# Loading the first batch's context in two DMA pieces, with its PE transposes split to match

A Trainium2 kernel in raw Bass, reviewed for correctness before it was run.

## The reference

~~~python
import numpy as np
import jax
import jax.numpy as jnp
def _softmax(x, axis=-1):
    return jax.nn.softmax(x, axis=axis)
def _gelu(x):
    return jax.nn.gelu(x, approximate=True)
def _silu(x):
    return jax.nn.silu(x)
def _sigmoid(x):
    return jax.nn.sigmoid(x)
def _layernorm(x, axis=-1, eps=1e-05):
    m = jnp.mean(x, axis=axis, keepdims=True)
    v = jnp.var(x, axis=axis, keepdims=True)
    return (x - m) / jnp.sqrt(v + eps)
def _scatter_add(tgt, idx, src, axis=0):
    return tgt.at[idx].add(src)
def _segment_sum(src, seg, n):
    return jax.ops.segment_sum(src, seg, n)
kernel_name = 'mk_xattn_seq_d1_seqx_r8_ee3dc8'
def setup_inputs(seed: int=0):
    np.random.seed(seed)
    _w = jnp.asarray
    def _rec_inputs():
        import jax
        import jax.numpy as jnp
        _rk = jax.random.key(seed)
        x = -0.0005207 + 1.001 * jax.random.normal(jax.random.fold_in(_rk, 1), (2, 256, 256), jnp.float32)
        _lenS = 256 - jax.random.randint(jax.random.fold_in(_rk, 7), (2,), 0, max(1, 256 // 4) + 1, jnp.int32)
        _lenS2 = 512 - jax.random.randint(jax.random.fold_in(_rk, 8), (2,), 0, max(1, 512 // 4) + 1, jnp.int32)
        _ctx_2048P = jax.random.normal(jax.random.fold_in(_rk, 11), (2, 16, 256), jnp.float32)
        _ctx_2048c = jax.random.dirichlet(jax.random.fold_in(_rk, 511), 0.3 * jnp.ones((16,), jnp.float32), (2, 512))
        _ctx_2048t = jnp.einsum('bsk,bkd->bsd', _ctx_2048c, _ctx_2048P)
        _ctx_2048t = _ctx_2048t * jax.lax.rsqrt(jnp.mean(jnp.square(_ctx_2048t)) + 1e-12) * 0.953939
        ctx_2048 = 2.81802e-05 + 1.00001 * (_ctx_2048t + 0.3 * jax.random.normal(jax.random.fold_in(_rk, 611), (2, 512, 256), jnp.float32))
        return (x, ctx_2048)
    x, ctx_2048 = _rec_inputs()
    def _L0_xattn_setup():
        import jax, jax.numpy as jnp
        import numpy as np
        B, Q, S1, S2 = (4, 32, 256, 256)
        D, H, K, F = (256, 16, 128, 1024)
        LN_EPS = 1e-05
        def _layer_norm(x, scale, offset):
            mu = jnp.mean(x, axis=-1, keepdims=True)
            var = jnp.var(x, axis=-1, keepdims=True)
            return (x - mu) * jax.lax.rsqrt(var + LN_EPS) * scale + offset
        def _cross_attention(q_in, kv_in, wq, bq, wk, bk, wv, bv, wo, bo, bias_k, bias_v):
            b, q_len, _ = q_in.shape
            t = kv_in.shape[1]
            qh = (q_in @ wq + bq).reshape(b, q_len, H, K)
            kh = (kv_in @ wk + bk).reshape(b, t, H, K)
            vh = (kv_in @ wv + bv).reshape(b, t, H, K)
            kh = jnp.concatenate([kh, jnp.broadcast_to(bias_k, (b, 1, H, K))], axis=1)
            vh = jnp.concatenate([vh, jnp.broadcast_to(bias_v, (b, 1, H, K))], axis=1)
            scale = jnp.sqrt(jnp.asarray(K, q_in.dtype))
            logits = jnp.einsum('bqhk,bthk->bhqt', qh, kh) / scale
            weights = jax.nn.softmax(logits, axis=-1)
            ctx = jnp.einsum('bhqt,bthk->bqhk', weights, vh).reshape(b, q_len, H * K)
            return ctx @ wo + bo
        def _forward(x, xf_1, xf_2, ln1_scale, ln1_offset, wq1, bq1, wk1, bk1, wv1, bv1, wo1, bo1, bias_k1, bias_v1, ln2_scale, ln2_offset, wq2, bq2, wk2, bk2, wv2, bv2, wo2, bo2, bias_k2, bias_v2, ln_mlp_scale, ln_mlp_offset, w_fc1, b_fc1, w_fc2, b_fc2):
            res = x
            h = _layer_norm(x, ln1_scale, ln1_offset)
            x = res + _cross_attention(h, xf_1, wq1, bq1, wk1, bk1, wv1, bv1, wo1, bo1, bias_k1, bias_v1)
            res = x
            h = _layer_norm(x, ln2_scale, ln2_offset)
            x = res + _cross_attention(h, xf_2, wq2, bq2, wk2, bk2, wv2, bv2, wo2, bo2, bias_k2, bias_v2)
            h = _layer_norm(x, ln_mlp_scale, ln_mlp_offset)
            h = jax.nn.gelu(h @ w_fc1 + b_fc1, approximate=False) @ w_fc2 + b_fc2
            return x + h
        key = jax.random.key(seed)
        ks = iter(jax.random.split(key, 64))
        def rn(shape, s=0.02):
            return jax.random.normal(next(ks), shape, jnp.float32) * s
        inp = {'x': rn((B, Q, D), 1.0), 'xf_1': rn((B, S1, D), 1.0), 'xf_2': rn((B, S2, D), 1.0)}
        for i in (1, 2):
            inp[f'ln{i}_scale'] = jnp.ones((D,), jnp.float32)
            inp[f'ln{i}_offset'] = jnp.zeros((D,), jnp.float32)
            inp[f'wq{i}'] = rn((D, H * K))
            inp[f'bq{i}'] = jnp.zeros((H * K,), jnp.float32)
            inp[f'wk{i}'] = rn((D, H * K))
            inp[f'bk{i}'] = jnp.zeros((H * K,), jnp.float32)
            inp[f'wv{i}'] = rn((D, H * K))
            inp[f'bv{i}'] = jnp.zeros((H * K,), jnp.float32)
            inp[f'wo{i}'] = rn((H * K, D))
            inp[f'bo{i}'] = jnp.zeros((D,), jnp.float32)
            inp[f'bias_k{i}'] = rn((1, 1, H, K))
            inp[f'bias_v{i}'] = rn((1, 1, H, K))
        inp['ln_mlp_scale'] = jnp.ones((D,), jnp.float32)
        inp['ln_mlp_offset'] = jnp.zeros((D,), jnp.float32)
        inp['w_fc1'] = rn((D, F))
        inp['b_fc1'] = jnp.zeros((F,), jnp.float32)
        inp['w_fc2'] = rn((F, D))
        inp['b_fc2'] = jnp.zeros((D,), jnp.float32)
        return inp
    _L0_xattn_all = _L0_xattn_setup()
    _L0_xattn_in = {k: v for k, v in _L0_xattn_all.items() if k in ('ln1_scale', 'ln1_offset', 'wq1', 'bq1', 'wk1', 'bk1', 'wv1', 'bv1', 'wo1', 'bo1', 'bias_k1', 'bias_v1', 'ln2_scale', 'ln2_offset', 'wq2', 'bq2', 'wk2', 'bk2', 'wv2', 'bv2', 'wo2', 'bo2', 'bias_k2', 'bias_v2', 'ln_mlp_scale', 'ln_mlp_offset', 'w_fc1', 'b_fc1', 'w_fc2', 'b_fc2')}
    del _L0_xattn_all
    return {'x': x, 'ctx_2048': ctx_2048, 'L0_xattn_ln1_scale': _L0_xattn_in['ln1_scale'], 'L0_xattn_ln1_offset': _L0_xattn_in['ln1_offset'], 'L0_xattn_wq1': _L0_xattn_in['wq1'], 'L0_xattn_bq1': _L0_xattn_in['bq1'], 'L0_xattn_wk1': _L0_xattn_in['wk1'], 'L0_xattn_bk1': _L0_xattn_in['bk1'], 'L0_xattn_wv1': _L0_xattn_in['wv1'], 'L0_xattn_bv1': _L0_xattn_in['bv1'], 'L0_xattn_wo1': _L0_xattn_in['wo1'], 'L0_xattn_bo1': _L0_xattn_in['bo1'], 'L0_xattn_bias_k1': _L0_xattn_in['bias_k1'], 'L0_xattn_bias_v1': _L0_xattn_in['bias_v1'], 'L0_xattn_ln2_scale': _L0_xattn_in['ln2_scale'], 'L0_xattn_ln2_offset': _L0_xattn_in['ln2_offset'], 'L0_xattn_wq2': _L0_xattn_in['wq2'], 'L0_xattn_bq2': _L0_xattn_in['bq2'], 'L0_xattn_wk2': _L0_xattn_in['wk2'], 'L0_xattn_bk2': _L0_xattn_in['bk2'], 'L0_xattn_wv2': _L0_xattn_in['wv2'], 'L0_xattn_bv2': _L0_xattn_in['bv2'], 'L0_xattn_wo2': _L0_xattn_in['wo2'], 'L0_xattn_bo2': _L0_xattn_in['bo2'], 'L0_xattn_bias_k2': _L0_xattn_in['bias_k2'], 'L0_xattn_bias_v2': _L0_xattn_in['bias_v2'], 'L0_xattn_ln_mlp_scale': _L0_xattn_in['ln_mlp_scale'], 'L0_xattn_ln_mlp_offset': _L0_xattn_in['ln_mlp_offset'], 'L0_xattn_w_fc1': _L0_xattn_in['w_fc1'], 'L0_xattn_b_fc1': _L0_xattn_in['b_fc1'], 'L0_xattn_w_fc2': _L0_xattn_in['w_fc2'], 'L0_xattn_b_fc2': _L0_xattn_in['b_fc2']}
def reference(x, ctx_2048, L0_xattn_ln1_scale, L0_xattn_ln1_offset, L0_xattn_wq1, L0_xattn_bq1, L0_xattn_wk1, L0_xattn_bk1, L0_xattn_wv1, L0_xattn_bv1, L0_xattn_wo1, L0_xattn_bo1, L0_xattn_bias_k1, L0_xattn_bias_v1, L0_xattn_ln2_scale, L0_xattn_ln2_offset, L0_xattn_wq2, L0_xattn_bq2, L0_xattn_wk2, L0_xattn_bk2, L0_xattn_wv2, L0_xattn_bv2, L0_xattn_wo2, L0_xattn_bo2, L0_xattn_bias_k2, L0_xattn_bias_v2, L0_xattn_ln_mlp_scale, L0_xattn_ln_mlp_offset, L0_xattn_w_fc1, L0_xattn_b_fc1, L0_xattn_w_fc2, L0_xattn_b_fc2):
    import jax
    import jax.numpy as jnp
    def _L0_xattn_ref(x, xf_1, xf_2, ln1_scale, ln1_offset, wq1, bq1, wk1, bk1, wv1, bv1, wo1, bo1, bias_k1, bias_v1, ln2_scale, ln2_offset, wq2, bq2, wk2, bk2, wv2, bv2, wo2, bo2, bias_k2, bias_v2, ln_mlp_scale, ln_mlp_offset, w_fc1, b_fc1, w_fc2, b_fc2):
        import jax, jax.numpy as jnp
        import numpy as np
        B, Q, S1, S2 = (4, 32, 256, 256)
        D, H, K, F = (256, 16, 128, 1024)
        LN_EPS = 1e-05
        def _layer_norm(x, scale, offset):
            mu = jnp.mean(x, axis=-1, keepdims=True)
            var = jnp.var(x, axis=-1, keepdims=True)
            return (x - mu) * jax.lax.rsqrt(var + LN_EPS) * scale + offset
        def _cross_attention(q_in, kv_in, wq, bq, wk, bk, wv, bv, wo, bo, bias_k, bias_v):
            b, q_len, _ = q_in.shape
            t = kv_in.shape[1]
            qh = (q_in @ wq + bq).reshape(b, q_len, H, K)
            kh = (kv_in @ wk + bk).reshape(b, t, H, K)
            vh = (kv_in @ wv + bv).reshape(b, t, H, K)
            kh = jnp.concatenate([kh, jnp.broadcast_to(bias_k, (b, 1, H, K))], axis=1)
            vh = jnp.concatenate([vh, jnp.broadcast_to(bias_v, (b, 1, H, K))], axis=1)
            scale = jnp.sqrt(jnp.asarray(K, q_in.dtype))
            logits = jnp.einsum('bqhk,bthk->bhqt', qh, kh) / scale
            weights = jax.nn.softmax(logits, axis=-1)
            ctx = jnp.einsum('bhqt,bthk->bqhk', weights, vh).reshape(b, q_len, H * K)
            return ctx @ wo + bo
        def _forward(x, xf_1, xf_2, ln1_scale, ln1_offset, wq1, bq1, wk1, bk1, wv1, bv1, wo1, bo1, bias_k1, bias_v1, ln2_scale, ln2_offset, wq2, bq2, wk2, bk2, wv2, bv2, wo2, bo2, bias_k2, bias_v2, ln_mlp_scale, ln_mlp_offset, w_fc1, b_fc1, w_fc2, b_fc2):
            res = x
            h = _layer_norm(x, ln1_scale, ln1_offset)
            x = res + _cross_attention(h, xf_1, wq1, bq1, wk1, bk1, wv1, bv1, wo1, bo1, bias_k1, bias_v1)
            res = x
            h = _layer_norm(x, ln2_scale, ln2_offset)
            x = res + _cross_attention(h, xf_2, wq2, bq2, wk2, bk2, wv2, bv2, wo2, bo2, bias_k2, bias_v2)
            h = _layer_norm(x, ln_mlp_scale, ln_mlp_offset)
            h = jax.nn.gelu(h @ w_fc1 + b_fc1, approximate=False) @ w_fc2 + b_fc2
            return x + h
        return _forward(x, xf_1, xf_2, ln1_scale, ln1_offset, wq1, bq1, wk1, bk1, wv1, bv1, wo1, bo1, bias_k1, bias_v1, ln2_scale, ln2_offset, wq2, bq2, wk2, bk2, wv2, bv2, wo2, bo2, bias_k2, bias_v2, ln_mlp_scale, ln_mlp_offset, w_fc1, b_fc1, w_fc2, b_fc2)
    x = _L0_xattn_ref(x, ctx_2048, ctx_2048, L0_xattn_ln1_scale, L0_xattn_ln1_offset, L0_xattn_wq1, L0_xattn_bq1, L0_xattn_wk1, L0_xattn_bk1, L0_xattn_wv1, L0_xattn_bv1, L0_xattn_wo1, L0_xattn_bo1, L0_xattn_bias_k1, L0_xattn_bias_v1, L0_xattn_ln2_scale, L0_xattn_ln2_offset, L0_xattn_wq2, L0_xattn_bq2, L0_xattn_wk2, L0_xattn_bk2, L0_xattn_wv2, L0_xattn_bv2, L0_xattn_wo2, L0_xattn_bo2, L0_xattn_bias_k2, L0_xattn_bias_v2, L0_xattn_ln_mlp_scale, L0_xattn_ln_mlp_offset, L0_xattn_w_fc1, L0_xattn_b_fc1, L0_xattn_w_fc2, L0_xattn_b_fc2)
    return x
_drawn_inputs = setup_inputs
def setup_inputs(seed=0):
    import zlib
    import numpy as np
    out = dict(_drawn_inputs(seed))
    spreads = {'L0_xattn_ln1_scale': (1.0, 0.6),
     'L0_xattn_ln1_offset': (0.0, 0.8),
     'L0_xattn_bq1': (0.0, 0.8),
     'L0_xattn_bk1': (0.0, 2.0),
     'L0_xattn_bv1': (0.0, 0.1),
     'L0_xattn_bo1': (0.0, 0.1),
     'L0_xattn_ln2_scale': (1.0, 0.6),
     'L0_xattn_ln2_offset': (0.0, 0.8),
     'L0_xattn_bq2': (0.0, 0.8),
     'L0_xattn_bk2': (0.0, 2.0),
     'L0_xattn_bv2': (0.0, 0.1),
     'L0_xattn_bo2': (0.0, 0.1),
     'L0_xattn_ln_mlp_scale': (1.0, 0.6),
     'L0_xattn_ln_mlp_offset': (0.0, 0.693),
     'L0_xattn_b_fc1': (0.0, 0.1),
     'L0_xattn_b_fc2': (0.0, 0.1)}
    factors = {'L0_xattn_wq1': 8.0,
     'L0_xattn_wk1': 8.0,
     'L0_xattn_bias_k1': 64.0,
     'L0_xattn_bias_v1': 64.0,
     'L0_xattn_wq2': 8.0,
     'L0_xattn_wk2': 8.0,
     'L0_xattn_bias_k2': 64.0,
     'L0_xattn_bias_v2': 64.0}
    for name, (base, spread) in spreads.items():
        noise = np.random.default_rng([zlib.crc32(name.encode()), seed]).standard_normal(out[name].shape)
        drawn = base * np.exp(spread * noise) if base else spread * noise
        out[name] = jnp.asarray(drawn.astype(out[name].dtype))
    for name, factor in factors.items():
        out[name] = (out[name] * factor).astype(out[name].dtype)
    return out
~~~

## The kernel before

This version passed the check below.

Parts that the change does not touch are left out, as marked.

~~~python
from contextlib import ExitStack
import concourse.bass as bass
from concourse import mybir
F32 = mybir.dt.float32
F32R = mybir.dt.float32r
ALU = mybir.AluOpType
ACT = mybir.ActivationFunctionType
AX_X = mybir.AxisListType.X
P = 128
BATCH, QLEN, CLEN, D = 2, 256, 512, 256
HEADS, HD, F = 16, 128, 1024
LAYERS = 2
LN_EPS = 1e-5
SCALE = float(HD) ** -0.5
DC = D // P
TOK = BATCH * QLEN
QT = TOK // P
QTB = QLEN // P
CT = BATCH * CLEN // P
CTB = CLEN // P
PW = 2 * HD
PAIRS = HEADS // 2
ALL_PAIRS = LAYERS * PAIRS
FT = F // P
FB = F - 2 * PW
NORMS = LAYERS + 1
PROLOGUES = ["prologue", "between"]
UNITS = [(0, 0), (1, 0), (0, 1), (1, 1)]
NU = len(UNITS)
NS = NU * QTB
NT = NU * 2
NK = 2 * BATCH
NQ = 2
NV = CT // 2
BQ, BK, BV, BIAS_K = 0, 1, 2, 3
BLK = 32
QB = P // BLK
RUN = CTB * QTB * BLK
S_BANKS = {"first": [3, 1, 0, 5, 2, 0, 4, 3], "step": [0, 1, 3, 4, 1, 2, 5, 0], "last": [0, 1, 3, 4, 2, 3, 4, 5]}
C_BANKS = {"step": [2, 0, 2, 5], "last": [2, 1, 0, 2], "own": [4, 1, 3, 4]}
V_BANKS = {"first": [None, None, 3, 2], "step": [5, 4, 0, 2], "last": [5, 0, 1, 3], "prologue": [3, 5], "between": [3, 0]}
K_BANKS = {"first": [5, 2, 3, 5], "step": [1, 3, 1, 3], "last": [2, 2, 1, 5], "prologue": [5, 4, 0, 1]}
FIRST_Q_BANKS = [2, 4]
Q_BANKS = {"first": [1, 0], "step": [3, 4]}
PT_BANKS = [3, 1, 4, 0, 3, 0, 5, 0]
H_BANKS = {"prologue": [2, 4], "between": [2, 4], "mlp": [0, 5]}
NORMS_ACT, NORMS_POOL = 3, 5
ACT_TILES, POOL_TILES = [0, 1, 0, 3], [2, 3, 5, 0]
NG = BATCH * FT
G_BANKS = [(n + 2) % 5 for n in range(NG)]
G_LAG = 6
WF1_PARTS = FB // PW
WARM_UP, KEEP_WARM = 6, 3
LOAD = 16
def build_program(nc, spill, x_in, ctx_in, wq_in, wk_in, wv_in, wo_in, vrows_in, head_rows_in,
                  dim_rows_in, out_rows_in, wf1_in, wf2_in, out):
    with ExitStack() as stack:
        def sb(name, shape, dt=F32):
            return stack.enter_context(nc.sbuf_tensor(name, shape, dt))
        def sem(name):
            return stack.enter_context(nc.semaphore(name))
        ring = [stack.enter_context(nc.psum_tensor(f"ring{i}", [P, 512], F32)) for i in range(5)]
        ring.append(stack.enter_context(nc.psum_tensor("ps_ctx", [P, 512], F32)))
        acc = [stack.enter_context(nc.psum_tensor(f"acc{i}", [P, 512], F32)) for i in range(2)]
        ident = sb("ident", [P, P])
        zeros = sb("zeros", [P, 512], F32R)
        minus_half = sb("minus_half", [P, QT])
# ... lines 68 to 95 left out
        vrows = sb("vrows", [P, 2, PW])
        vbias = sb("vbias", [P, PW])
        q_hi, q_lo = sb("q_hi", [P, 2, TOK], F32R), sb("q_lo", [P, 2, TOK], F32R)
        k_hi, k_lo = sb("k_hi", [P, 2, CT * P], F32R), sb("k_lo", [P, 2, CT * P], F32R)
        v_sum = sb("v_sum", [P, 2, 2 * PW])
        v_hi, v_lo = sb("v_hi", [P, CT, PW], F32R), sb("v_lo", [P, CT, PW], F32R)
        probs = sb("probs", [P, NU, QTB, CLEN])
        row_max = sb("row_max", [P, NU, QTB])
        shift = sb("shift", [P, NU, QTB])
        p_learned = sb("p_learned", [P, NU, QTB])
        row_sum = sb("row_sum", [P, NU, QTB])
        total = sb("total", [P, NU, QTB])
        inv = sb("inv", [P, NU, QTB])
        blocks = sb("blocks", [P, 2, QB, CTB, QTB, BLK])
        pT_hi, pT_lo = sb("pT_hi", [P, 2, CTB, QLEN], F32R), sb("pT_lo", [P, 2, CTB, QLEN], F32R)
        o_hi, o_lo = sb("o_hi", [P, 2, TOK], F32R), sb("o_lo", [P, 2, TOK], F32R)
        wf_raw = sb("wf_raw", [P, 2, 512])
        wf1_hi, wf1_lo = sb("wf1_hi", [P, DC, FB], F32R), sb("wf1_lo", [P, DC, FB], F32R)
        wf2_hi, wf2_lo = sb("wf2_hi", [P, FT, D], F32R), sb("wf2_lo", [P, FT, D], F32R)
        wf2_spare = [w[:].bitcast(F32).rearrange("p f d -> p (f d)") for w in (wf2_hi, wf2_lo)]
        def moved_to(u):
            return wf2_spare[u // 2][:, u % 2 * QB * RUN:(u % 2 + 1) * QB * RUN].rearrange("p (i r) -> p i r", r=RUN)
        def moved(u):
            return moved_to(u).rearrange("p i (c q) -> p c i q", c=CTB)
        def own_tile(part, u, q):
            return part[:, u % 2, :, :].rearrange("p c (i q r) -> p (c i) q r", q=QTB, r=BLK)[:, :, q, :]
        def k_tile(j, where):
            return divmod(j, BATCH) if where != "prologue" else (j % 2, j // 2)
        def g_full(n):
            return v_sum[:, n // 2 % 2, n % 2 * QLEN:(n % 2 + 1) * QLEN]
        c_raw = probs[:].rearrange("p u q t -> p (u q t)")[:, 0:CT * D].rearrange("p (t d) -> p t d", d=D)
        def hidden(part_k, part_v, n):
            part = part_k[:].rearrange("p h t -> p (h t)") if n < NG // 2 else part_v[:].rearrange("p t c -> p (t c)")
            return part[:, n % (NG // 2) * QLEN:(n % (NG // 2) + 1) * QLEN]
        c_loaded = [sem(f"c_loaded{b}") for b in range(BATCH)]
        x_loaded, rows_loaded, out_rows_loaded = sem("x_loaded"), sem("rows_loaded"), sem("out_rows_loaded")
        wq_loaded, wk_loaded, wv_loaded, wo_loaded = (sem(f"w{n}_loaded") for n in "qkvo")
        wq_split, wk_split, wv_split, wo_split = (sem(f"w{n}_split") for n in "qkvo")
        wq_rounded, wk_rounded, wv_rounded, wo_rounded = (sem(f"w{n}_rounded") for n in "qkvo")
        wf_loaded = [sem(f"wf_loaded{i}") for i in range(2)]
        wf_rounded, wf_split = sem("wf_rounded"), sem("wf_split")
        ident_ready, zeros_ready = sem("ident_ready"), sem("zeros_ready")
        cT_filled, cT_rounded, cT_split = sem("cT_filled"), sem("cT_rounded"), sem("cT_split")
        cols_filled, cols_copied, cols_ready, cols_moved = (sem(f"cols_{n}") for n in ("filled", "copied", "ready", "moved"))
        x_ready, bn_done, stats_ready = sem("x_ready"), sem("bn_done"), sem("stats_ready")
        eps_added, rstd_ready, z_ready = sem("eps_added"), sem("rstd_ready"), sem("z_ready")
        h_filled, h_drained, h_rounded, h_split = (sem(f"h_{n}") for n in ("filled", "drained", "rounded", "split"))
        res_ready = sem("res_ready")
        k_filled, k_rounded, k_split = sem("k_filled"), sem("k_rounded"), sem("k_split")
        q_filled, q_rounded, q_split = sem("q_filled"), sem("q_rounded"), sem("q_split")
        v_filled, v_summed, v_rounded, v_split = (sem(f"v_{n}") for n in ("filled", "summed", "rounded", "split"))
        s_filled, max_done, shift_ready = sem("s_filled"), sem("max_done"), sem("shift_ready")
        exp_done, total_done, inv_ready = sem("exp_done"), sem("total_done"), sem("inv_ready")
        p_ready_act, p_ready_pool = sem("p_ready_act"), sem("p_ready_pool")
        blocks_ready, moves_passed = sem("blocks_ready"), sem("moves_passed")
        spilled, landed = [sem(f"spilled{u}") for u in range(NU)], [sem(f"landed{u}") for u in range(NU)]
        pT_rounded, pT_split = sem("pT_rounded"), [sem(f"pT_split{u}") for u in range(NU)]
        own_filled, own_rounded, own_split = sem("own_filled"), sem("own_rounded"), sem("own_split")
        o_filled, o_rounded, o_split = sem("o_filled"), sem("o_rounded"), sem("o_split")
        outputs_done, acc_filled = sem("outputs_done"), sem("acc_filled")
        g_filled, gelu_done, g_rounded, g_split = (sem(f"g_{n}") for n in ("filled", "gelu", "rounded", "split"))
        passed, stored = sem("passed"), sem("stored")
        block = stack.enter_context(nc.Block())
        @block.sync
        def _(sp):
            def load_wk(n):
                sp.dma_start(wk_raw[:].rearrange("p c n -> p (c n)"), wk_in[:, bass.ds(n * DC * PW, DC * PW)]).then_inc(wk_loaded, LOAD)
            def load_wq(n):
                sp.dma_start(wq_raw[:].rearrange("p c n -> p (c n)"), wq_in[:, bass.ds(n * DC * PW, DC * PW)]).then_inc(wq_loaded, LOAD)
            def load_wv(n):
                sp.dma_start(wv_raw[:].rearrange("p c n -> p (c n)"), wv_in[:, bass.ds(n * DC * PW, DC * PW)]).then_inc(wv_loaded, LOAD)
                sp.dma_start(vrows[:].rearrange("p r n -> p (r n)"), vrows_in[:, bass.ds(n * 2 * PW, 2 * PW)].to_broadcast([P, 2 * PW])).then_inc(wv_loaded, LOAD)
            def load_wo(n):
                sp.dma_start(wo_raw[:].rearrange("p h n -> p (h n)"), wo_in[:, bass.ds(n * 2 * D, 2 * D)]).then_inc(wo_loaded, LOAD)
            for b in range(BATCH):
                sp.dma_start(c_raw[:, CTB * b:CTB * (b + 1), :], ctx_in[b].rearrange("(p t) d -> p t d", t=CTB)).then_inc(c_loaded[b], LOAD)
                if b == 0:
                    load_wk(0)
                    sp.dma_start(head_rows[:], head_rows_in).then_inc(rows_loaded, LOAD)
                    sp.dma_start(dim_rows[:], dim_rows_in).then_inc(rows_loaded, LOAD)
            sp.dma_start(x_sb[:].rearrange("p (b t) d -> p b (t d)", b=BATCH), x_in.rearrange("b (p t) d -> p b (t d)", t=QTB)).then_inc(x_loaded, LOAD)
            load_wv(0)
            load_wq(0)
            load_wo(0)
            sp.dma_start(out_rows[:], out_rows_in.rearrange("(o r) n -> o r n", o=1).to_broadcast([P, NORMS, D])).then_inc(out_rows_loaded, LOAD)
            sp.wait_ge(wk_split, 1)
            load_wk(1)
            sp.wait_ge(wv_split, 1)
            load_wv(1)
            sp.wait_ge(wq_split, 1)
            load_wq(1)
            def load_mlp(part):
                if part < WF1_PARTS:
                    src = wf1_in[:, 2 * PW * part:2 * PW * (part + 1)].rearrange("p (c n) -> p c n", c=DC)
                    dst = wf_raw[:, part % 2, :].rearrange("p (c n) -> p c n", c=DC)
                else:
                    src = wf2_in[:, 2 * D * (part - WF1_PARTS):2 * D * (part - WF1_PARTS + 1)].rearrange("p (f n) -> p f n", n=D)
                    dst = wf_raw[:, part % 2, :].rearrange("p (f n) -> p f n", n=D)
                if part >= 2:
                    sp.wait_ge(wf_split, part - 1)
                sp.dma_start(dst, src).then_inc(wf_loaded[part % 2], LOAD)
            def hold(semaphore, value):
                sp.wait_ge(semaphore, value)
                sp.sem_inc(moves_passed, 1)
            def write_blocks(pair, layer, u, first):
                done = pair - layer
                if not first or layer > 0:
                    hold(landed[u], QB * LOAD * done)
                hold(blocks_ready, NU * done + u + 1)
                sp.dma_start(spill[u].rearrange("p g r -> p (g r)"),
                             blocks[:, u % 2, :, :, :, :].rearrange("p g c q b -> p (g c q b)")).then_inc(spilled[u], LOAD)
            def read_blocks(pair, layer, u, first):
                done = pair - layer
                if not first or layer > 0:
                    hold(pT_split[u], done)
                hold(spilled[u], LOAD * (done + 1))
                for g in range(QB):
                    sp.dma_start(moved_to(u)[BLK * g:BLK * (g + 1), :, :],
                                 spill[u].rearrange("(i a) g r -> a i g r", a=BLK)[:, :, g, :]).then_inc(landed[u], LOAD)
            def step(pair, layer, first=False, wq=True, wv=True):
                sp.wait_ge(wk_split, pair + 2)
                load_wk(pair + 2)
                if first:
                    sp.wait_ge(wq_split, pair + 2)
                    load_wq(pair + 2)
                else:
                    sp.wait_ge(wo_split, pair)
                    load_wo(pair)
                for half in range(2):
                    for u in (2 * half, 2 * half + 1):
                        write_blocks(pair, layer, u, first)
                    for u in (2 * half, 2 * half + 1):
                        read_blocks(pair, layer, u, first)
                if wq:
                    sp.wait_ge(wq_split, pair + 3)
                    load_wq(pair + 3)
                if wv:
                    sp.wait_ge(wv_split, pair + 2)
                    load_wv(pair + 2)
            def last_step(pair, final=False):
                if not final:
                    sp.wait_ge(wk_split, pair + 2)
                    load_wk(pair + 2)
                sp.wait_ge(wo_split, pair)
                load_wo(pair)
                if not final:
                    sp.wait_ge(wo_split, pair + 1)
                    load_wo(pair + 1)
                    sp.wait_ge(wv_split, pair + 2)
                    load_wv(pair + 2)
            load_mlp(0)
            load_mlp(1)
            step(0, 0, first=True)
            with sp.Fori(1, PAIRS - 1) as pair:
                step(pair, 0)
            last_step(PAIRS - 1)
# ... lines 252 to 260 left out
            for b in range(BATCH):
                tiles = slice(QTB * b, QTB * (b + 1))
                sp.wait_ge(x_ready, BATCH * LAYERS + b + 1)
                sp.dma_start(out[b].rearrange("(p t) d -> p t d", t=QTB), x_sb[:, tiles, :]).then_inc(stored, LOAD)
            sp.wait_ge(stored, BATCH * LOAD)
        @block.gpsimd
        def _(pool):
# ... lines 268 to 274 left out
            def split_wk(n):
                hold(wk_loaded, (n + 1) * LOAD)
                split_tile(wk_raw[:], wk_hi[:], wk_lo[:], wk_rounded, n + 1, wk_split)
            def split_wq(n):
                hold(wq_loaded, (n + 1) * LOAD)
                split_tile(wq_raw[:], wq_hi[:], wq_lo[:], wq_rounded, n + 1, wq_split)
            def value_bias(n):
                pool.wait_ge(wv_loaded, (2 * n + 2) * LOAD)
                pool.tensor_tensor(vbias[:], vrows[:, 0, :], vrows[:, 1, :], ALU.subtract)
            def split_wv(n):
                split_tile(wv_raw[:], wv_hi[:], wv_lo[:], wv_rounded, n + 1, wv_split)
            def split_wo(n):
                hold(wo_loaded, (n + 1) * LOAD)
                split_tile(wo_raw[:], wo_hi[:], wo_lo[:], wo_rounded, n + 1, wo_split)
            def split_mlp(part):
                pool.wait_ge(wf_loaded[part % 2], (part // 2 + 1) * LOAD)
                if part < WF1_PARTS:
                    hi = wf1_hi[:, :, PW * part:PW * (part + 1)]
                    lo = wf1_lo[:, :, PW * part:PW * (part + 1)]
                    raw = wf_raw[:, part % 2, :].rearrange("p (c n) -> p c n", c=DC)
                else:
                    f = 2 * (part - WF1_PARTS)
                    hi, lo = wf2_hi[:, f:f + 2, :], wf2_lo[:, f:f + 2, :]
                    raw = wf_raw[:, part % 2, :].rearrange("p (f n) -> p f n", n=D)
                split_tile(raw, hi, lo, wf_rounded, part + 1, wf_split)
            def inverse_deviation(norm, b):
                tiles = slice(QTB * b, QTB * (b + 1))
                half = BATCH * norm + b + 1
                pool.wait_ge(stats_ready, half)
                pool.tensor_scalar(var_eps[:, tiles], mean_var[:, tiles, 1], 1.0, LN_EPS, ALU.mult, ALU.add).then_inc(eps_added, 1)
                pool.wait_ge(eps_added, half)
                pool.tensor_tensor(rstd[:, tiles], var_eps[:, tiles], minus_half[:, tiles], ALU.pow).then_inc(rstd_ready, 1)
            def residual(norm):
                if norm == 0:
                    pool.wait_ge(out_rows_loaded, LOAD)
                rows = out_rows[:, norm:norm + 1, :].to_broadcast([P, QT, D])
                pool.tensor_tensor(x_res[:], x_sb[:], rows, ALU.add).then_inc(res_ready, 1)
            def value_rest(pair, m):
                pool.wait_ge(v_rounded, NV * pair + m + 1)
                pool.tensor_tensor(v_lo[:, 2 * m:2 * m + 2, :], v_sum[:, m % 2, :].rearrange("p (t c) -> p t c", c=PW),
                                   v_hi[:, 2 * m:2 * m + 2, :].bitcast(F32), ALU.subtract).then_inc(v_split, 1)
            def normalise(pair, u, tiles):
                hold(inv_ready, NU * pair + u + 1)
                for q in tiles:
                    pool.tensor_scalar(probs[:, u, q, :], probs[:, u, q, :], inv[:, u, q:q + 1], 0.0, ALU.mult, ALU.add).then_inc(p_ready_pool, 1)
            def moved_rest(pair, layer, u):
# ... lines 321 to 323 left out
            pool.memset(zeros[:].bitcast(F32), 0.0).then_inc(zeros_ready, 1)
            pool.memset(ident[:], 0.0).then_inc(ident_ready, 1)
            pool.memset(minus_half[:], -0.5)
            pool.wait_ge(ident_ready, 1)
            pool.affine_select(out=ident[:], in_=ident[:], compare_op=ALU.not_equal, fill=1.0, base=0,
                               pattern=[[-1, P]], channel_multiplier=1).then_inc(ident_ready, 1)
            split_wk(0)
# ... lines 331 to 337 left out
            def prologue(layer):
                first = PAIRS * layer
                if layer == 0:
# ... lines 341 to 346 left out
                    split_wk(1)
                else:
                    inverse_deviation(layer, 1)
                    pool.wait_ge(k_filled, NK * (first + 1))
# ... lines 351 to 429 left out
        def _(act):
            def column(group, pair, h, where):
                return cols[:, group, h:h + 1] if where not in PROLOGUES else step_cols[:, pair, group, h:h + 1]
            def round_k(pair, j, where):
                h, b = k_tile(j, where)
# ... lines 435 to 445 left out
            def round_v(pair, m, layer=None):
# ... lines 447 to 449 left out
                act.activation(v_hi[:, 2 * m:2 * m + 2, :], v_sum[:, m % 2, :].rearrange("p (t c) -> p t c", c=PW),
                               ACT.Copy).then_inc(v_rounded, 1)
            def normalise(pair, u, tiles):
                act.wait_ge(inv_ready, NU * pair + u + 1)
                for q in tiles:
                    act.activation(probs[:, u, q, :], probs[:, u, q, :], ACT.Copy, scale=inv[:, u, q:q + 1]).then_inc(p_ready_act, 1)
            def round_moved(pair, layer, u, first=False):
                act.wait_ge(landed[u], QB * LOAD * (pair - layer + 1))
                if u < 2:
                    if not first or layer > 0:
                        act.wait_ge(o_filled, NU * (pair - 1) + u + 3)
                else:
                    act.wait_ge(o_filled, NU * pair + u - 1)
                act.activation(pT_hi[:, u % 2, :, :].rearrange("p c (i q) -> p c i q", i=QB), moved(u), ACT.Copy).then_inc(pT_rounded, 1)
            def round_own(pair, layer, j):
                u, q = divmod(j, 2)
                act.wait_ge(own_filled, NT * layer + j + 1)
                if u < 2:
                    act.wait_ge(o_filled, NU * (pair - 1) + u + 3)
                else:
                    act.wait_ge(o_filled, NU * pair + u - 1)
                act.activation(own_tile(pT_hi, u, q), ring[PT_BANKS[j]][:].rearrange("p (n r) -> p n r", r=BLK), ACT.Copy).then_inc(own_rounded, 1)
            def round_o(pair, u, where, bias=None):
                h, b = UNITS[u]
                act.wait_ge(o_filled, NU * pair + u + 1)
                act.activation(o_hi[:, h, b * QLEN:(b + 1) * QLEN], ring[C_BANKS[where][u]][:, 0:QLEN], ACT.Identity,
                               bias=cols[:, BV, h:h + 1] if where != "own" else step_cols[:, pair + 2, BV, h:h + 1]).then_inc(o_rounded, 1)
            def exponential(pair, u, q, where, layer, first=False):
                act.wait_ge(shift_ready, NS * pair + QTB * u + q + 1)
# ... lines 479 to 499 left out
            def prologue(layer):
                first = PAIRS * layer
                if layer == 0:
# ... lines 503 to 509 left out
                    round_v(0, 0)
                else:
                    round_h(layer, 0)
                    round_v(first, 0)
# ... lines 514 to 575 left out
            def last_step(pair, layer, final=False):
# ... lines 577 to 615 left out
                if not final:
                    round_k(pair + 1, 2, "last")
                    round_k(pair + 1, 3, "last")
                else:
                    act.activation(table_load[:], dim_cols[:, 0:1], ACT.Gelu)
            def round_c(j):
                b, c = divmod(j, DC)
                act.wait_ge(cT_filled, j + 1)
                act.activation(cT_hi[:, c, b * CLEN:(b + 1) * CLEN], ring[j][:], ACT.Copy).then_inc(cT_rounded, 1)
            round_c(0)
# ... lines 626 to 647 left out
        def _(dve):
            def column(group, pair, h, where):
                return cols[:, group, h:h + 1] if where not in PROLOGUES else step_cols[:, pair, group, h:h + 1]
            def split_k(pair, j, where):
                h, b = k_tile(j, where)
# ... lines 653 to 675 left out
            def transpose_blocks(pair, layer, u, first=False):
                done = pair - layer
                if u < 2:
                    if not first or layer > 0:
                        dve.wait_ge(spilled[u + 2], LOAD * done)
                else:
                    dve.wait_ge(spilled[u - 2], LOAD * (done + 1))
                if ACT_TILES[u]:
                    dve.wait_ge(p_ready_act, NORMS_ACT * pair + ACT_TILES[u])
# ... lines 685 to 699 left out
            def split_o(pair, u, where):
# ... lines 701 to 703 left out
                dve.scalar_tensor_tensor(out=o_lo[:, h, part], in0=ring[C_BANKS[where][u]][:, 0:QLEN],
                                         scalar=cols[:, BV, h:h + 1] if where != "own" else step_cols[:, pair + 2, BV, h:h + 1],
                                         in1=o_hi[:, h, part].bitcast(F32), op0=ALU.add, op1=ALU.subtract).then_inc(o_split, 1)
            def maximum(pair, u, q, where):
# ... lines 708 to 739 left out
            def scale_h(norm, b, where):
                dve.wait_ge(h_filled, BATCH * norm + b + 1)
                for c in range(DC):
                    rows, filled = h_full[:, c, b * QLEN:(b + 1) * QLEN], ring[H_BANKS[where][b]][:, c * QLEN:(c + 1) * QLEN]
                    if norm < LAYERS:
                        rows = rows.rearrange("p (q i r) -> p i q r", q=QTB, r=BLK)
                        filled = filled.rearrange("p (i q r) -> p i q r", q=QTB, r=BLK)
                    dve.tensor_scalar(rows, filled,
                                      dim_cols[:, 4 * norm + c:4 * norm + c + 1],
                                      dim_cols[:, 4 * norm + DC + c:4 * norm + DC + c + 1], ALU.mult, ALU.add).then_inc(h_drained, 1)
# ... lines 750 to 755 left out
            def prologue(layer):
                first, where = PAIRS * layer, PROLOGUES[layer]
                if layer == 0:
# ... lines 759 to 771 left out
                    split_h(0, 1)
                else:
                    split_k(first, 2, "last")
                    split_h(layer, 0)
# ... lines 776 to 923 left out
            dve.tensor_copy(dim_cols[:], ring[4][:, P:P + 20]).then_inc(cols_copied, 1)
            dve.wait_ge(x_loaded, LOAD)
            stats(0, 0)
            split_c(2)
# ... lines 928 to 955 left out
        def _(pe):
# ... lines 957 to 985 left out
            def transpose_own(j):
                u, q = divmod(j, 2)
                for t in range(CTB):
                    last = pe.transpose(ring[PT_BANKS[j]][:, t * P:(t + 1) * P], probs[:, u, q, t * P:(t + 1) * P], ident[:])
                last.then_inc(own_filled, 1)
            def context(u, where):
                h, b = UNITS[u]
                cols = slice(h * HD, (h + 1) * HD)
                product(ring[C_BANKS[where][u]][:, 0:QLEN],
                        [(v_hi[:, CTB * b + t, cols], v_lo[:, CTB * b + t, cols], pT_hi[:, u % 2, t, :], pT_lo[:, u % 2, t, :])
                         for t in range(CTB)]).then_inc(o_filled, 1)
            def output(h, b, stop=False):
                for t in range(QTB):
# ... lines 999 to 1011 left out
            def transpose_z(norm, b, where):
                pe.wait_ge(z_ready, QT * norm + QTB * (b + 1))
                for c in range(DC):
                    for t in range(QTB):
                        last = pe.transpose(ring[H_BANKS[where][b]][:, c * QLEN + t * P:c * QLEN + (t + 1) * P],
                                            z_sb[:, QTB * b + t, c * P:(c + 1) * P], ident[:])
                last.then_inc(h_filled, 1)
            def first_keys():
# ... lines 1020 to 1031 left out
            def prologue(layer):
                first, where = PAIRS * layer, PROLOGUES[layer]
                if layer == 0:
# ... lines 1035 to 1039 left out
                    transpose_z(0, 1, where)
                else:
                    pe.wait_ge(wv_split, first + 1)
                    project_v(0, where)
# ... lines 1044 to 1147 left out
            def last_step(pair, layer, final=False):
# ... lines 1149 to 1175 left out
                pe.wait_ge(v_split, NV * pair)
                pe.wait_ge(pT_split[2], done)
                pe.wait_ge(v_summed, NV * pair + 2)
                context(2, "last")
                unit_output(0)
                pe.wait_ge(o_split, NU * (pair - 1) + 2)
                project_v(2, "last")
                pe.wait_ge(pT_split[3], done)
                pe.wait_ge(exp_done, NS * pair + 5)
                context(3, "last")
                pe.wait_ge(exp_done, NS * pair + 6)
                transpose_own(0)
                pe.wait_ge(p_ready_pool, NORMS_POOL * pair + 2)
                pe.wait_ge(v_summed, NV * pair + 3)
                transpose_own(1)
                pe.wait_ge(p_ready_act, NORMS_ACT * pair + 1)
                pe.wait_ge(exp_done, NS * pair + 7)
                transpose_own(2)
                pe.wait_ge(p_ready_pool, NORMS_POOL * pair + 3)
                transpose_own(3)
                unit_output(1)
                pe.wait_ge(own_split, own + 1)
                project_v(3, "last")
                unit_output(2)
                if not final:
                    pe.wait_ge(wk_split, pair + 2)
                    pe.wait_ge(o_split, NU * pair)
                    project_k(0, "last")
                pe.wait_ge(o_split, NU * pair)
                unit_output(3).then_inc(outputs_done, 1)
                pe.wait_ge(v_split, NV * pair + 2)
                pe.wait_ge(own_split, own + 3)
                context(0, "own")
                pe.wait_ge(own_split, own + 4)
                context(1, "own")
                pe.wait_ge(p_ready_pool, NORMS_POOL * pair + 4)
                transpose_own(4)
                pe.wait_ge(p_ready_pool, NORMS_POOL * (pair + 1))
                transpose_own(5)
                pe.wait_ge(o_split, NU * pair + 1)
                unit_output(0)
                pe.wait_ge(o_split, NU * pair + 2)
                unit_output(1, stop=True)
                if not final:
                    project_k(1, "last")
                pe.wait_ge(p_ready_act, NORMS_ACT * pair + 2)
                pe.wait_ge(exp_done, NS * (pair + 1))
                transpose_own(6)
                pe.wait_ge(p_ready_act, NORMS_ACT * (pair + 1))
                pe.wait_ge(own_split, own + 6)
                transpose_own(7)
                pe.wait_ge(v_split, NV * (pair + 1))
                context(2, "own")
                if not final:
                    project_k(2, "last")
                pe.wait_ge(own_split, own + 8)
                context(3, "own")
                if not final:
                    project_k(3, "last")
                pe.wait_ge(o_split, NU * pair + 3)
                unit_output(2)
                if not final:
                    pe.wait_ge(k_split, NK * (pair + 1) + 2)
                transpose_z(layer + 1, 0, "mlp" if final else "between")
                pe.wait_ge(o_split, NU * (pair + 1))
                unit_output(3, stop=True)
            pe.wait_ge(zeros_ready, 1)
            keep_warm(WARM_UP)
            pe.wait_ge(ident_ready, 2)
            def transpose_c(b):
                pe.wait_ge(c_loaded[b], LOAD)
                for c in range(DC):
                    for t in range(CTB):
                        last = pe.transpose(ring[DC * b + c][:, t * P:(t + 1) * P], c_raw[:, CTB * b + t, c * P:(c + 1) * P], ident[:])
                    last.then_inc(cT_filled, 1)
            transpose_c(0)
            pe.wait_ge(rows_loaded, 2 * LOAD)
            pe.transpose(ring[4][:, 0:P], head_rows[:], ident[:])
            pe.transpose(ring[4][:, P:P + 20], dim_rows[:], ident[0:20, 0:20]).then_inc(cols_filled, 1)
            first_keys()
            transpose_c(1)
            pe.wait_ge(cols_copied, 2)
            project_k(1, "prologue")
            pe.wait_ge(cT_split, DC * BATCH)
            project_k(2, "prologue")
            for layer in range(LAYERS):
                prologue(layer)
                first_step(PAIRS * layer, layer)
                with nc.Fori(PAIRS * layer + 1, PAIRS * (layer + 1) - 1, engines=(mybir.EngineType.PE,), hint_back_edge=True) as pair:
                    step(pair, layer)
                last_step(PAIRS * (layer + 1) - 1, layer, final=layer == LAYERS - 1)
            def hidden_layer(n):
                b, f = divmod(n, FT)
                if f < 2:
                    w_hi, w_lo, cols = wk_hi, wk_lo, slice(f * P, (f + 1) * P)
                    pe.wait_ge(wk_split, ALL_PAIRS + 1)
                elif f < 4:
                    w_hi, w_lo, cols = wq_hi, wq_lo, slice((f - 2) * P, (f - 1) * P)
                    pe.wait_ge(wq_split, ALL_PAIRS + 1)
                else:
                    w_hi, w_lo, cols = wf1_hi, wf1_lo, slice((f - 4) * P, (f - 3) * P)
                    pe.wait_ge(wf_split, (f - 4) // 2 + 1)
                if n >= 5:
                    pe.wait_ge(gelu_done, n - 4)
                part = slice(b * QLEN, (b + 1) * QLEN)
                product(ring[G_BANKS[n]][:, 0:QLEN], [(w_hi[:, c, cols], w_lo[:, c, cols], h_hi[:, c, part], h_lo[:, c, part])
                                                      for c in range(DC)]).then_inc(g_filled, 1)
            def mlp_output(n):
                b, f = divmod(n, FT)
                pe.wait_ge(g_split, n + 1)
                pe.wait_ge(wf_split, WF1_PARTS + 1 + f // 2)
                for t in range(QTB):
                    toks = slice(t * P, (t + 1) * P)
                    last = product(acc[b][:, t * D:(t + 1) * D],
                                   [(hidden(k_hi, v_hi, n)[:, toks], hidden(k_lo, v_lo, n)[:, toks], wf2_hi[:, f, :], wf2_lo[:, f, :])],
                                   start=False, stop=f == FT - 1 and t == QTB - 1)
                if f == FT - 1:
                    last.then_inc(acc_filled, 1)
            clear_acc(LAYERS, 0)
            keep_warm(KEEP_WARM)
            pe.wait_ge(h_split, BATCH * LAYERS + 1)
            for n in range(NG + G_LAG):
                if n == 6:
                    transpose_z(LAYERS, 1, "mlp")
                    clear_acc(LAYERS, 1)
                if n == FT:
                    pe.wait_ge(h_split, BATCH * NORMS)
                if n < NG:
                    hidden_layer(n)
                if n >= G_LAG:
                    mlp_output(n - G_LAG)
def kernel(**inputs):
    import numpy as np
    import concourse.bacc as bacc
    from concourse.bass_utils import run_bass_kernel_spmd
    def a(name):
        return np.asarray(inputs["L0_xattn_" + name])
    def heads(name):
        return [a(f"{name}{layer}").reshape(HEADS, HD) for layer in (1, 2)]
    arrays = {
        "x_in": np.asarray(inputs["x"]),
        "ctx_in": np.asarray(inputs["ctx_2048"]),
        "wq_in": np.concatenate([a("wq1"), a("wq2"), a("w_fc1")[:, PW:2 * PW]], axis=1),
        "wk_in": np.concatenate([a("wk1"), a("wk2"), a("w_fc1")[:, :PW]], axis=1),
        "wv_in": np.concatenate([a("wv1"), a("wv2")], axis=1),
        "wo_in": np.concatenate([a("wo1"), a("wo2")], axis=0),
        "vrows_in": np.stack([np.concatenate([a("bv1"), a("bv2")]),
                              np.concatenate([a("bias_v1").ravel(), a("bias_v2").ravel()])]),
        "head_rows_in": np.concatenate(heads("bq") + heads("bk") + heads("bias_v") + heads("bias_k"), axis=0),
        "dim_rows_in": np.concatenate([a(n) for n in ("ln1_scale", "ln1_offset", "ln2_scale", "ln2_offset",
                                                      "ln_mlp_scale", "ln_mlp_offset", "b_fc1")]).reshape(20, P),
# ... lines 1327 to 1330 left out
    def by_pair(w, width):
        rows, cols = w.shape
        return w.reshape(rows // P, P, cols // width, width).transpose(1, 2, 0, 3).reshape(P, -1)
    def by_row_tiles(w):
        rows, cols = w.shape
        return w.reshape(rows // P, P, cols).transpose(1, 0, 2).reshape(P, -1)
    for name in ("wq_in", "wk_in", "wv_in", "wf1_in"):
        arrays[name] = by_pair(arrays[name], PW)
# ... lines 1339 to 1343 left out
    args = [nc.dram_tensor(name, v.shape, mybir.dt.from_np(v.dtype), kind="ExternalInput").ap() for name, v in arrays.items()]
    spill = nc.dram_tensor("spill", (NU, P, QB, RUN), F32, kind="Internal").ap()
    args.append(nc.dram_tensor("out", (BATCH, QLEN, D), F32, kind="ExternalOutput").ap())
# ... lines 1347 to 1350 left out
~~~

## The change

The change shortens the start of the kernel by letting the tensor engine begin transposing batch 0's context before all of it has arrived. The load of `c_raw` for batch 0 becomes two DMAs of two token tiles each, both counted on `c_loaded[0]`. The PE transposes tiles 0 and 1 of both column chunks after the first 16 counts, then tiles 2 and 3 after 32. `cT_filled` is still raised once per column chunk, and batch 1 keeps its single load.

~~~diff
--- before.py
+++ after.py
@@ -167,13 +167,17 @@
                 sp.dma_start(vrows[:].rearrange("p r n -> p (r n)"), vrows_in[:, bass.ds(n * 2 * PW, 2 * PW)].to_broadcast([P, 2 * PW])).then_inc(wv_loaded, LOAD)
             def load_wo(n):
                 sp.dma_start(wo_raw[:].rearrange("p h n -> p (h n)"), wo_in[:, bass.ds(n * 2 * D, 2 * D)]).then_inc(wo_loaded, LOAD)
             for b in range(BATCH):
-                sp.dma_start(c_raw[:, CTB * b:CTB * (b + 1), :], ctx_in[b].rearrange("(p t) d -> p t d", t=CTB)).then_inc(c_loaded[b], LOAD)
+                rows, half = ctx_in[b].rearrange("(p t) d -> p t d", t=CTB), CTB // 2
                 if b == 0:
+                    for t in (0, half):
+                        sp.dma_start(c_raw[:, t:t + half, :], rows[:, t:t + half, :]).then_inc(c_loaded[b], LOAD)
                     load_wk(0)
                     sp.dma_start(head_rows[:], head_rows_in).then_inc(rows_loaded, LOAD)
                     sp.dma_start(dim_rows[:], dim_rows_in).then_inc(rows_loaded, LOAD)
+                else:
+                    sp.dma_start(c_raw[:, CTB * b:CTB * (b + 1), :], rows).then_inc(c_loaded[b], LOAD)
             sp.dma_start(x_sb[:].rearrange("p (b t) d -> p b (t d)", b=BATCH), x_in.rearrange("b (p t) d -> p b (t d)", t=QTB)).then_inc(x_loaded, LOAD)
             load_wv(0)
             load_wq(0)
             load_wo(0)
@@ -1247,9 +1251,15 @@
                 for c in range(DC):
                     for t in range(CTB):
                         last = pe.transpose(ring[DC * b + c][:, t * P:(t + 1) * P], c_raw[:, CTB * b + t, c * P:(c + 1) * P], ident[:])
                     last.then_inc(cT_filled, 1)
-            transpose_c(0)
+            for half, tiles in enumerate(((0, 1), (2, 3))):
+                pe.wait_ge(c_loaded[0], LOAD * (half + 1))
+                for c in range(DC):
+                    for t in tiles:
+                        last = pe.transpose(ring[c][:, t * P:(t + 1) * P], c_raw[:, t, c * P:(c + 1) * P], ident[:])
+                    if half == 1:
+                        last.then_inc(cT_filled, 1)
             pe.wait_ge(rows_loaded, 2 * LOAD)
             pe.transpose(ring[4][:, 0:P], head_rows[:], ident[:])
             pe.transpose(ring[4][:, P:P + 20], dim_rows[:], ident[0:20, 0:20]).then_inc(cols_filled, 1)
             first_keys()
~~~

## The check

The check is the build for the chip, then a run in the instruction-level simulator with its race detector on. The run must end, and the outputs must be finite and agree with the reference within bounds. The ways it can end:

A. it passes
B. a data race: two accesses to the same memory (SBUF, PSUM or DRAM) that nothing orders, a PSUM bank conflict among them
C. a semaphore race: a wait that different increments can meet, or an increment or clear that is not ordered with a wait and can change what the wait sees
D. deadlock or hang: instructions wait on each other for ever, whether the build finds the cycle, the simulator stops, or the run times out
E. NaN or inf turns up in an output or on the way
F. wrong values: finite, but they differ from the reference by more than the check allows
G. a read of memory that was never written or still holds another tile's data, or an access out of bounds
H. the build refuses the kernel: no space, an operand or instruction that the hardware rules do not allow, or a check of the builder such as low-precision accumulation
I. the chip stops the program with an error

## The review, before the run

**Semaphore `c_loaded[0]`.** The sync queue issues both pieces back to back: `for t in (0, half): sp.dma_start(c_raw[:, t:t + half, :], rows[:, t:t + half, :]).then_inc(c_loaded[b], LOAD)`. Nothing between them waits, so both are in flight together on one semaphore. The PE then waits `pe.wait_ge(c_loaded[0], LOAD * (half + 1))`, first for 16 and then for 32.

The wait for 32 is sound, because 32 is the sum of everything that ever increments this semaphore. The wait for 16 is not tied to the first DMA. Both access patterns have 128 partitions as their slowest dimension, so each transfer spreads over 16 DMA engines and each engine posts its own +1.

Eleven counts from the first piece and five from the second also make 16. The PE would then read columns of tiles 0 and 1 that five engines have not yet landed. The Trainium skill's page "DMA: Bandwidth & Descriptors" says that completion is not FIFO per issuing engine, and describes this case of two in-flight DMAs sharing a semaphore. Issuing both from the same queue does not repair it.

**How the rest of the kernel treats this.**
- `rows_loaded` takes two DMAs, and the PE waits `2 * LOAD`.
- `wv_loaded` takes two per pair, and the wait is `(2 * n + 2) * LOAD`.
- `landed[u]` takes four, and the wait is a multiple of `QB * LOAD`.
- `wf_loaded` is a list of two, so that parts 0 and 1, in flight together, have one semaphore each.
- `wk_loaded` and `wq_loaded` are reused only after the matching `_split` wait, which follows the earlier landing.

No other wait shown stops at a partial total of DMAs in flight together. The new wait for 16 is the only one.

**Data in `c_raw`.** The two pieces write disjoint ranges, tiles 0–1 and 2–3. If the detector credited the wait to neither DMA, the same defect would show as a data race between the DMA write and the PE read. On a chip, unlanded bytes could also be read before they are written. Both are consequences of the ambiguous wait, which should be reported first.

**PSUM.** Each `ring[c]` bank gets four transposes into disjoint 128-column ranges, as before. The order is now bank 0, bank 1, bank 0, bank 1. The fp32 transposes do not accumulate. A later one clearing written-bits in the bank leaves the earlier data in place, so the interleaving is safe.

**`cT_filled`.** The increment is under `if half == 1`, once per `c`, so batch 0 gives 2 and `transpose_c(1)` gives 2 more. `act.wait_ge(cT_filled, j + 1)` still sees 1 and 2 in order. PE matmuls complete in program order, so the second-half increment also covers the first-half transposes of that bank.

**Shapes and indices.** `CTB` is 4 and `half` is 2, so source and destination slices are both [128, 2, 256]. The tile index `t` equals `CTB * b + t` for b = 0. The identity operand and output slices are unchanged.

**Batch 1.** The `else` branch keeps one DMA and `transpose_c(1)` waits for 16. That is sound.

**Deadlock.** Both increments always arrive and no wait exceeds 32. The sync queue gains no wait.

**Names.** `rows` and `half` in the sync block, and `half`, `tiles`, `c` and `t` in the PE block, are plain Python loop names. No visible helper there depends on an outer value of them.

**Numerics.** The values and operations are the same as before.

The place that deserves the least trust is the first trip of the new PE loop, where 16 is awaited with 32 counts already in flight. The remaining doubt is whether the detector treats two DMAs of one queue as ordered. A semaphore per half would remove the fault.

Chances: A 10%, B 8%, C 77%, D 1%, E 1%, F 1%, G 1%, H 1%, I 0%.

Forecast: C

## The result

The version failed with a semaphore race.

~~~text
SemaphoreRace: PE (I-2691) waits for semaphore $100 c_loaded0 >= 16, which can be met by SP (I-52) (incremented it to 16) and also by SP (I-53) (incremented it to 32): on hardware the wait may pass after either.
~~~

## The repair

A later version passed the same check. Against the failing version:

~~~diff
--- before.py
+++ after.py
@@ -121,19 +121,19 @@
             return part[:, u % 2, :, :].rearrange("p c (i q r) -> p (c i) q r", q=QTB, r=BLK)[:, :, q, :]
         def k_tile(j, where):
             return divmod(j, BATCH) if where != "prologue" else (j % 2, j // 2)
         def g_full(n):
             return v_sum[:, n // 2 % 2, n % 2 * QLEN:(n % 2 + 1) * QLEN]
         c_raw = probs[:].rearrange("p u q t -> p (u q t)")[:, 0:CT * D].rearrange("p (t d) -> p t d", d=D)
         def hidden(part_k, part_v, n):
             part = part_k[:].rearrange("p h t -> p (h t)") if n < NG // 2 else part_v[:].rearrange("p t c -> p (t c)")
             return part[:, n % (NG // 2) * QLEN:(n % (NG // 2) + 1) * QLEN]
-        c_loaded = [sem(f"c_loaded{b}") for b in range(BATCH)]
+        c_loaded, c_rest_loaded = [sem(f"c_loaded{b}") for b in range(BATCH)], sem("c_rest_loaded")
         x_loaded, rows_loaded, out_rows_loaded = sem("x_loaded"), sem("rows_loaded"), sem("out_rows_loaded")
         wq_loaded, wk_loaded, wv_loaded, wo_loaded = (sem(f"w{n}_loaded") for n in "qkvo")
         wq_split, wk_split, wv_split, wo_split = (sem(f"w{n}_split") for n in "qkvo")
         wq_rounded, wk_rounded, wv_rounded, wo_rounded = (sem(f"w{n}_rounded") for n in "qkvo")
         wf_loaded = [sem(f"wf_loaded{i}") for i in range(2)]
         wf_rounded, wf_split = sem("wf_rounded"), sem("wf_split")
         ident_ready, zeros_ready = sem("ident_ready"), sem("zeros_ready")
         cT_filled, cT_rounded, cT_split = sem("cT_filled"), sem("cT_rounded"), sem("cT_split")
         cols_filled, cols_copied, cols_ready, cols_moved = (sem(f"cols_{n}") for n in ("filled", "copied", "ready", "moved"))
@@ -164,20 +164,20 @@
                 sp.dma_start(wq_raw[:].rearrange("p c n -> p (c n)"), wq_in[:, bass.ds(n * DC * PW, DC * PW)]).then_inc(wq_loaded, LOAD)
             def load_wv(n):
                 sp.dma_start(wv_raw[:].rearrange("p c n -> p (c n)"), wv_in[:, bass.ds(n * DC * PW, DC * PW)]).then_inc(wv_loaded, LOAD)
                 sp.dma_start(vrows[:].rearrange("p r n -> p (r n)"), vrows_in[:, bass.ds(n * 2 * PW, 2 * PW)].to_broadcast([P, 2 * PW])).then_inc(wv_loaded, LOAD)
             def load_wo(n):
                 sp.dma_start(wo_raw[:].rearrange("p h n -> p (h n)"), wo_in[:, bass.ds(n * 2 * D, 2 * D)]).then_inc(wo_loaded, LOAD)
             for b in range(BATCH):
                 rows, half = ctx_in[b].rearrange("(p t) d -> p t d", t=CTB), CTB // 2
                 if b == 0:
-                    for t in (0, half):
-                        sp.dma_start(c_raw[:, t:t + half, :], rows[:, t:t + half, :]).then_inc(c_loaded[b], LOAD)
+                    sp.dma_start(c_raw[:, :half, :], rows[:, :half, :]).then_inc(c_loaded[b], LOAD)
+                    sp.dma_start(c_raw[:, half:CTB, :], rows[:, half:, :]).then_inc(c_rest_loaded, LOAD)
                     load_wk(0)
                     sp.dma_start(head_rows[:], head_rows_in).then_inc(rows_loaded, LOAD)
                     sp.dma_start(dim_rows[:], dim_rows_in).then_inc(rows_loaded, LOAD)
                 else:
                     sp.dma_start(c_raw[:, CTB * b:CTB * (b + 1), :], rows).then_inc(c_loaded[b], LOAD)
             sp.dma_start(x_sb[:].rearrange("p (b t) d -> p b (t d)", b=BATCH), x_in.rearrange("b (p t) d -> p b (t d)", t=QTB)).then_inc(x_loaded, LOAD)
             load_wv(0)
             load_wq(0)
             load_wo(0)
@@ -1246,20 +1246,21 @@
             pe.wait_ge(zeros_ready, 1)
             keep_warm(WARM_UP)
             pe.wait_ge(ident_ready, 2)
             def transpose_c(b):
                 pe.wait_ge(c_loaded[b], LOAD)
                 for c in range(DC):
                     for t in range(CTB):
                         last = pe.transpose(ring[DC * b + c][:, t * P:(t + 1) * P], c_raw[:, CTB * b + t, c * P:(c + 1) * P], ident[:])
                     last.then_inc(cT_filled, 1)
-            for half, tiles in enumerate(((0, 1), (2, 3))):
-                pe.wait_ge(c_loaded[0], LOAD * (half + 1))
+            for half, loaded in enumerate((c_loaded[0], c_rest_loaded)):
+                tiles = range(half * CTB // 2, (half + 1) * CTB // 2)
+                pe.wait_ge(loaded, LOAD)
                 for c in range(DC):
                     for t in tiles:
                         last = pe.transpose(ring[c][:, t * P:(t + 1) * P], c_raw[:, t, c * P:(c + 1) * P], ident[:])
                     if half == 1:
                         last.then_inc(cT_filled, 1)
             pe.wait_ge(rows_loaded, 2 * LOAD)
             pe.transpose(ring[4][:, 0:P], head_rows[:], ident[:])
             pe.transpose(ring[4][:, P:P + 20], dim_rows[:], ident[0:20, 0:20]).then_inc(cols_filled, 1)
             first_keys()
~~~

## Which parts matter

Each of these was run through the same check:

- only the part of the repair at lines 130 to 130 (from `c_loaded = [sem(f"c_loaded{b}") for b in range(BATCH)]`) of the failing version: failed with a semaphore race, as before
- the repair without its part at lines 173 to 174 (from `for t in (0, half):`) of the failing version: failed with a semaphore race, as before
- the repair without its part at lines 1255 to 1256 (from `for half, tiles in enumerate(((0, 1), (2, 3))):`) of the failing version: deadlocked ("DeadlockException: Deadlock detected! / simulate(): machine quiescent with 41 timeline(s) still parked — deadlock: /   core 0 I-1696: parked on SemWait { wait: SyncWait { sync_type: semaphore, id: 125, ant_name: Some("cT_rounded"), wait_mode: sem_ge_imm, wait_value: Some(1), wait_reg: None }, receive_overhead_ns: 7 }")

## Why

The sync queue issues two DMAs for batch 0 on one semaphore, with no wait between them: `for t in (0, half): sp.dma_start(c_raw[:, t:t + half, :], rows[:, t:t + half, :]).then_inc(c_loaded[b], LOAD)`. The PE then runs `pe.wait_ge(c_loaded[0], LOAD * (half + 1))`, which asks for 16 on its first trip and 32 on its second.

The first trip is meant to say that tiles 0 and 1 have landed. Both transfers can be in flight by then, and each adds 16 in total. A value of 16 therefore does not identify the first DMA: 11 counts from one and 5 from the other also reach it.

The tool reports this wait. `c_loaded0 >= 16` can be met by SP (I-52), which took the semaphore to 16, and also by SP (I-53), which took it to 32. The second trip's wait for 32 is not in the message. 32 is all that ever reaches that semaphore, so that wait is sound.

The repair has three working parts.

- The declaration adds `c_rest_loaded`. Alone it changes no increment and no wait, and that run failed with a semaphore race, as before.
- The sync lines put the second DMA on `c_rest_loaded`, so that `c_loaded[0]` receives only 16. With these lines left out, both DMAs stay on `c_loaded[0]`, the PE still waits there for 16, and the run failed with a semaphore race, as before.
- The PE loop waits `LOAD` on each semaphore in turn. With this part left out, the PE still asks for 32 on `c_loaded[0]`, which now stops at 16, and the run deadlocked.

That deadlock is a wait with no producer left.

- In code order the sync block comes first. Its only increment of `c_loaded[0]` is the first DMA's 16.
- In the act block, `round_c` waits at `act.wait_ge(cT_filled, j + 1)` before it raises `cT_rounded`.
- In the PE block, the second trip waits for 32, and `cT_filled` is raised only after that wait, under `if half == 1`.

So the PE holds up `cT_filled`, ACT is held at its wait, and `cT_rounded` stays at 0. The message's I-1696 is parked on `cT_rounded` at 1. Its engine is not printed; it is probably the DVE's `split_c`, whose body is left out above.

The sync lines and the PE lines are therefore needed together, and both need the declared name. They cure the fault rather than silence the check. Each semaphore now has one DMA behind it, so 16 can only mean that this DMA has landed in full.

Other edits in the repair play no part. `tiles = range(half * CTB // 2, (half + 1) * CTB // 2)` gives 0, 1 and then 2, 3, the same tiles as the tuples. Writing `c_raw[:, :half, :]` and `c_raw[:, half:CTB, :]` in place of the loop covers the same bytes; the unrolling only lets the two DMAs name different semaphores. The interleaved transposes into `ring[0]` and `ring[1]` and the placing of `cT_filled` are unchanged in the version that passed.

The evidence does not settle whether a wrong value would have appeared, because the check stopped at the ambiguous wait. Keeping one semaphore and waiting for 32 before all eight transposes should also remove the race, at the cost of the overlap; not run.

## On a chip

Yes, it could do harm: the Trainium skill's page "DMA: Bandwidth & Descriptors" says that two DMAs in flight on one semaphore can fill each other's count, and reports partitions read stale on trn2 in such a case. Here the PE could transpose parts of tiles 0 and 1 of `c_raw` before they land and carry wrong context into the keys and values, with no error. This rests on that page and on the code; no run on a chip is shown.

## The review in hindsight

The review named the cause, the wait and the letter. The deciding step was to ask, for each value awaited, which increments could make it up: 32 is "the sum of everything that ever increments this semaphore", while 16 could be eleven counts of one DMA and five of the other.

Comparing the new wait with the kernel's other multi-DMA semaphores also helped. In the lines shown, `rows_loaded` is awaited at its full total, and `wf_loaded` already uses one semaphore per load in flight. The suggested remedy, "A semaphore per half", is what the repair does. The doubt left open, whether two DMAs of one queue count as ordered, is answered by the tool's message for the increments of these two on one semaphore: they do not.

One statement left its condition unsaid: "The fp32 transposes do not accumulate." The skill's page on PSUM says that nothing accumulates when transposes packed into one bank all carry the first-matmul flag, and the flags of `pe.transpose` are not shown. The conclusion about the banks still stands, since the repaired version keeps the same order of transposes and passes.

## What to carry to other kernels

When one DMA is cut into pieces so that a consumer can start early, check whether any wait stops at a partial total while several pieces can be in flight. Issuing them in order on one queue does not make the first 16 counts belong to the first piece. Give each piece its own semaphore, and change the increments and the waits together: with the new increments and the old wait for 32, this kernel deadlocked.
